# A change to a kernel

A Trainium2 kernel in raw Bass. Each change is traced through the code before it is run; then its result is given, and at the end why.

## The inputs

From the reference program:

~~~python
kernel_name = 'mk_gnn_ffn_d1_gnn_r8_8d9202'
~~~

The reference program's inputs, by name, type and shape:

~~~text
x: float32 [6250, 256]
src: int32 [206250]
dst: int32 [206250]
L0_gnn_W: float32 [256, 256]
L0_gnn_b: float32 [256]
L0_gnn_prelu_a: float32 [256]
L0_ffn_Wr: float32 [256, 8]
L0_ffn_br: float32 [8]
L0_ffn_W1: float32 [8, 256, 512]
L0_ffn_b1: float32 [8, 512]
L0_ffn_W2: float32 [8, 512, 256]
L0_ffn_b2: float32 [8, 256]
L0_ffn_gamma: float32 [256]
L0_ffn_beta: float32 [256]
~~~

## The kernel

This version passes the check below. Parts that the changes do not touch are left out, as marked.

~~~python
import itertools
from contextlib import ExitStack
import concourse.bass as bass
from concourse import mybir
ALU = mybir.AluOpType
ACT = mybir.ActivationFunctionType
AXX = mybir.AxisListType.X
F32 = mybir.dt.float32
F32R = mybir.dt.float32r
BF16 = mybir.dt.bfloat16
I32 = mybir.dt.int32
U32 = mybir.dt.uint32
ds = bass.ds
P = 128
# ... lines 15 to 22 left out
ROWS = GROUPS * CPG
STEPS = 4
SG = GROUPS // STEPS
SC = SG * CPG
PAIR = 2
# ... lines 28 to 30 left out
U = 9
# ... lines 32 to 40 stand in the diff
def padded_edges(E):
    return P * edge_columns(E) + max(P * U, P * GCH, edge_columns(E))
def gnn_ffn_kernel(nc, a, out, E):
    x, src, dst, pairs = a["x"], a["src"], a["dst"], a["pairs"]
    N, D = out.shape
    NX, _, F = a["W1"].shape
    T = -(-N // P)
    REST = N - (T - 1) * P
    KD, KF = D // P, F // P
# ... lines 50 to 56 left out
    WIN = [(lo * T, hi * T) for lo, hi in WINDOWS]
# ... lines 58 to 67 left out
    GT = 3
# ... lines 69 to 74 left out
    assert COUNT_AT + GROUPS == T
    assert FIX_ENDS[-1] == HELD and FIX_ENDS[HELD - 1] < FIRST
    ROOT = float(D) ** 0.5
    WARM = (12, 12, 8)
    CF = TOP_K * KF
    GATHERED = list(range(GFROM, T - 3, GSTEP))
    DENSE = [d for d in range(T) if d not in GATHERED]
# ... lines 82 to 93 stand in the diff
        return [m * GCH + j for j in range(lo, hi) if j < GCH]
    def followers(i, s):
        return [n + RING for n in chunks(i, s) if n + RING < NGATH * GCH] if i < ND else []
    assert T % 4 == 1 and T == NG * GT + 1 and NG % 2 == 0
    assert T * P << POS_BITS < 1 << 24 and COLS % SEGS == 0 and SEG <= 256 and SEGS * USED % SC == 0
    assert HSTEPS % 2 == 0 and STEPS % 2 == 0 and KEYS <= 512 and MID <= 256
    assert CUTS == (WINDOWS[0][0], WINDOWS[1][0], WINDOWS[0][1], WINDOWS[2][0], WINDOWS[1][1], WINDOWS[2][1]) and CUTS[0] == 0 and CUTS[-1] == GN
    x1_dram = nc.dram_tensor("x1_dram", (T * P, D), F32, kind="Internal").ap()
    h_table = nc.dram_tensor("h_table", (T * P, 2 * D), F32, kind="Internal").ap()
    with ExitStack() as ctx:
        def sb(name, shape, dt=F32):
            return ctx.enter_context(nc.sbuf_tensor(name, shape, dt))
        def sem(name):
            return ctx.enter_context(nc.semaphore(name))
# ... lines 108 to 114 left out
        ones = sb("ones", [P, P])
        zero = sb("zero", [P, P])
        dinv = sb("dinv", [P, T])
        eps = sb("eps", [P, 1])
        neg_half = sb("neg_half", [P, 1])
        bias_bc = sb("bias_bc", [P, D])
# ... lines 121 to 153 left out
        scale = sb("scale", [P, T])
        mvb = sb("mvb", [P, 2])
        mean = sb("mean", [P, T])
        sd = sb("sd", [P, T])
        sd1 = sb("sd1", [P, T])
        rstd = sb("rstd", [P, T])
        shift = sb("shift", [P, T])
        stats = sb("stats", [P, 6])
# ... lines 162 to 169 stand in the diff
        route = sb("route", [1, 12, NX])
        route_ix = sb("route_ix", [1, 8], U32)
        zmean = sb("zmean", [P, KD])
# ... lines 173 to 179 left out
        RING_AT = TAB_AT - RING * (2 * D + P) * WORD - 2 * GCH * 2 * WORD - 64
# ... lines 181 to 199 left out
        W = room("W", [P, KD, D + 1])
        below = room("below", [P, NCUT, ROWS])
        before = room("before", [T, NCUT, T])
# ... lines 203 to 270 left out
        banks = [ctx.enter_context(nc.psum_tensor(f"bank{i}", [P, 512], F32)) for i in range(8)]
        h_ps, turn_ps, deg = banks[0:2], banks[2:4], banks[4]
        cum_ps, off_ps, flag_ps = banks[5], banks[6], banks[7]
        adj_ps, acc, zsum, rt_ps = banks[0:SG], banks[4:6], banks[6], banks[7]
        first_ps = banks[4:7]
        acc_row = banks[6]
# ... lines 277 to 330 left out
        row_in = [sem(f"row_in{u}") for u in range(RING)]
# ... lines 332 to 340 left out
        bank_ready = sem("bank_ready")
# ... lines 342 to 351 stand in the diff
        zacc_clear = sem("zacc_clear")
        zsum_done = sem("zsum_done")
# ... lines 354 to 367 left out
        zsum_ready = sem("zsum_ready")
# ... lines 369 to 373 left out
        b1_ready = sem("b1_ready")
# ... lines 375 to 381 stand in the diff
        z_made = sem("z_made")
# ... lines 383 to 399 left out
        EPI = 8
# ... lines 401 to 406 left out
        def hold(eng, semaphore, value):
            eng.wait_ge(semaphore, value)
            if not isinstance(value, int):
                eng.sem_inc(held, 1)
        def tile_landed(d):
# ... lines 412 to 420 stand in the diff
            return tab[:, t, 0:D]
# ... lines 422 to 425 left out
        def tab_made(eng):
            eng.wait_ge(lo_made, T - HELD)
            eng.wait_ge(lo_fixed, HELD)
        def is_dense(eng):
            eng.wait_ge(flag_ready, 1)
            return eng.value_load(flag[0:1, 0:1], min_val=0, max_val=EDGES + CPG * T * ROWS + T) == 0
        def by_runs(eng):
            eng.wait_ge(runs_flag_ready, 1)
# ... lines 434 to 449 left out
        def _(sp):
# ... lines 451 to 461 left out
            def load_late():
                sp.dma_start(b1_rows[:, :], a["b1"].rearrange("e (k p) -> (e k) p", p=P)).then_inc(late_in, 16)
                for buf, name in ((gamma_bc, "gamma"), (beta_bc, "beta")):
                    sp.dma_start(buf[:, :], a[name].rearrange("(o n) -> o n", o=1).to_broadcast([P, D])).then_inc(late_in, 16)
            def load_list(m):
                at = sp.value_load(starts[0:1, GATHERED[m]:GATHERED[m] + 1], min_val=0, max_val=2 * EDGES)
                sp.dma_start(lists[:, m % 2, :, :], pairs.rearrange("e s -> (e s)")[ds(at, 2 * P * GCH)].rearrange("(p c s) -> p c s", c=GCH, s=2)).then_inc(list_in[m % 2], 16)
            with sp.If(is_dense(sp)):
                for lo, hi in TABLE_PARTS:
                    if lo < HELD:
                        sp.wait_ge(lo_fixed, hi)
                    else:
                        sp.wait_ge(lo_made, hi - HELD)
                    sp.dma_start(h_table[lo * P:hi * P, :].rearrange("(t p) d -> p t d", p=P), tab[:, lo:hi, :].bitcast(F32)).then_inc(h_kept, 16)
                sp.wait_ge(starts_ready, 1)
                tab_made(sp)
# ... lines 478 to 484 stand in the diff
                        sp.dma_start(xin[:, d % 2, :], x[(d + 2) * P:(d + 3) * P, :]).then_inc(tile_by_sp[d % 2], 16)
                    if d in GATHERED[:NGATH - 2]:
                        m = GATHERED.index(d)
                        sp.wait_ge(row_used, (m + 1) * GCH)
                        load_list(m + 2)
                    if d == GATHERED[-1]:
                        sp.wait_ge(row_used, NGATH * GCH)
                        load_late()
                for d in (T - 2, T - 1):
                    landed, value = x1_landed(d)
                    sp.wait_ge(landed, value)
                sp.sem_inc(x1_out, T)
# ... lines 497 to 528 left out
        def _(pool):
# ... lines 530 to 544 left out
            for buf, value in ((order[:, :], 0.0), (zero[:, :], 0.0), (before[:, :, :], 1.0),
                               (below[:, :, :], 1.0), (neg_half[:, :], -0.5)):
                g.memset(buf, value).then_inc(consts, 1)
# ... lines 548 to 552 left out
            for i, node in enumerate(CUTS):
                cols = below[:, i, :].rearrange("p (j g) -> p j g", j=CPG)
                g.affine_select(out=cols, in_=cols, compare_op=ALU.is_gt, fill=0.0, base=node,
# ... lines 556 to 578 stand in the diff
                    g.dma_start(x1f[:, k, :, :], x1_group(k, GT)).then_inc(x1_in[k], 16)
            with pool.If(is_dense(pool)):
                def load_edges(i):
                    k = i % 2
                    pool.wait_ge(raw_free, i + 1)
                    g.tensor_copy(edge_ix[k][:, :], starts[:, DENSE[i]:DENSE[i] + 1]).then_inc(edge_ix_ready, 1)
# ... lines 585 to 594 left out
                def gather(n):
                    m, c, u = n // GCH, n % GCH, n % RING
                    if n == 0:
                        pool.wait_ge(h_kept, 16 * len(TABLE_PARTS))
                    if c == 0:
                        pool.wait_ge(list_in[m % 2], m // 2 * 16 + 16)
                    if n >= RING:
                        pool.wait_ge(row_used, n - RING + 1)
                    g.indirect_dma_start(
                        out=row[:, u, :].bitcast(F32), out_offset=None, in_=h_table,
                        in_offset=bass.IndirectOffsetOnAxis(ap=lists[:, m % 2, c, 0:1], axis=0),
                        bounds_check=T * P - 1).then_inc(row_in[u], 16)
                def ends(i):
                    d = DENSE[i]
                    if i + 4 < ND:
# ... lines 610 to 631 stand in the diff
                            load_tile(d + 2, d % 2)
                        landed, value = x1_landed(d)
                        pool.wait_ge(landed, value)
# ... lines 635 to 641 left out
                add_loop(1)
                for i in range(ND):
                    ends(i)
                pool.wait_ge(acc_ready, T)
                load_x1()
            with pool.Else():
                tab_made(pool)
                for buf, pattern, m in ((gpos, [[RANGE, NRANGE]], COLS), (block_node, [[P, T]], 0), (batch_starts, [[BATCH, MAXB]], 0)):
# ... lines 650 to 652 left out
                def gathers(d, nodes):
                    load_tile(d, 0)
                    _, n, first = block_edges(pool, d)
                    with pool.Fori(0, n) as j:
                        b = first + j
                        for h, (lo, hi) in enumerate(PARTS):
                            pool.wait_ge(src_in[h], (b + 1) * 16)
                            for u in range(lo, hi):
                                hold(pool, slot_free, b * U + (u + 1))
                                g.indirect_dma_start(
# ... lines 663 to 669 stand in the diff
                with pool.Fori(0, T - 1) as d:
                    gathers(d, P)
                gathers(T - 1, REST)
                pool.wait_ge(acc_ready, T)
                pool.wait_ge(x1_out, T + 2)
                load_x1()
            def bc(row, n):
                return row[:, :].rearrange("p (o d) -> p o d", o=1).to_broadcast([P, n, D])
            def prepare(gr, k, n, ahead):
                hold(pool, done, gr * (2 * GT) + 2 * GT)
                hold(pool, z_made, gr * GT + n)
                g.tensor_tensor(zb[:, k, 0:n, :], zf[:, k, 0:n, :], bc(b2w, n), ALU.add).then_inc(prep, 1)
# ... lines 682 to 712 left out
        def _(dve):
# ... lines 714 to 895 left out
            def x1_sum(d, sums):
# ... lines 897 to 915 stand in the diff
                    landed, value = tile_landed(d)
                    dve.wait_ge(landed, value)
# ... lines 918 to 935 stand in the diff
                    source, target = raw[:, k, :, 0], raw[:, k, :, 1]
# ... lines 937 to 940 left out
                    v.scalar_tensor_tensor(out=place_row[:, :], in0=blk_i[:, :], scalar=float(-P), in1=source, op0=ALU.mult, op1=ALU.add).then_inc(decoded, 1)
                    v.scalar_tensor_tensor(out=wide[:, :], in0=target, scalar=float(T), in1=blk_i[:, :], op0=ALU.mult, op1=ALU.add).then_inc(decoded, 1)
                    dve.wait_ge(decoded, b * 4 + 4)
                    dve.sem_inc(raw_free, 1)
                    v.tensor_scalar(key_row[:, :], wide[:, :], first_key[:, DENSE[b]:DENSE[b] + 1], float(MID), ALU.add, ALU.min).then_inc(decoded, 1)
# ... lines 946 to 953 left out
                def key_rows(b, k, s, j):
                    lo, hi = WIN[j]
# ... lines 956 to 964 left out
                def hot_rows(i, s):
                    for n in chunks(i, s):
                        m, c, u = n // GCH, n % GCH, n % RING
                        if c == 0:
                            dve.wait_ge(list_in[m % 2], m // 2 * 16 + 16)
                            v.tensor_scalar(own_dst[:, :], lists[:, m % 2, :, 1], float(-P * GATHERED[m]), None, ALU.add).then_inc(own_dst_made, 1)
                            dve.wait_ge(own_dst_made, m + 1)
                        if n >= RING:
                            dve.wait_ge(row_used, n - RING + 1)
                        v.tensor_scalar(hot_row[:, u, :], iota[:, :], own_dst[:, c:c + 1], None, ALU.is_equal).then_inc(hot_row_made, 1)
                def rows_of(b):
                    k = b % 2
                    d = DENSE[b - 2]
                    beside = b > 2 and d - 1 in GATHERED
                    hot_step(b, k, 0)
                    if b + 1 < ND:
                        decode(b + 1)
# ... lines 982 to 988 stand in the diff
                    hot_rows(b - 1, 2)
                    hot_step(b, k, 2)
                    if beside:
                        x1_stats(d - 1, (d - 1) % 2, 0)
                    elif b > 1:
                        x1_sum(d, acc[k])
# ... lines 995 to 1001 stand in the diff
                among = pro[0]
# ... lines 1003 to 1005 left out
                for s in range(STEPS):
# ... lines 1007 to 1012 left out
# ... lines 1013 to 1038 stand in the diff
                last_tiles({})
# ... lines 1040 to 1047 left out
                def over_blocks(r):
                    return r[:, :].rearrange("p (o g) -> p o g", o=1).to_broadcast(shape)
                node_b = block_node[:, :].rearrange("p (t o) -> p t o", o=1).to_broadcast(shape)
# ... lines 1051 to 1084 left out
                dve.sem_inc(table_ready, 1)
                with dve.Fori(0, T) as d:
                    _, n, first = block_edges(dve, d)
                    with dve.Fori(0, n) as j:
# ... lines 1089 to 1091 left out
                        v.tensor_scalar(dst_loc[:, :], dst_ix[:, :], block_node[:, ds(d, 1)], None, ALU.subtract).then_inc(loc_ready, 1)
                        dve.wait_ge(loc_ready, b + 1)
                        dve.sem_inc(dst_free, 1)
                        for u in range(U):
                            dve.wait_ge(slot_free, b * U + (u + 1))
# ... lines 1097 to 1105 stand in the diff
                ins.then_inc(rt, 1)
# ... lines 1107 to 1112 left out
            dve.wait_ge(zsum_ready, 1)
            rstep(v.tensor_scalar(zmean[:, :], zsum[:, 0:KD], 1.0 / N, None, ALU.mult))
            dve.wait_ge(rt_pe, 1)
            rstep(v.scalar_tensor_tensor(out=row(0), in0=rt_ps[0:1, 0:NX], scalar=-1.0, in1=br[:, :], op0=ALU.mult, op1=ALU.subtract))
# ... lines 1117 to 1227 left out
        @block.scalar
# ... lines 1229 to 1235 stand in the diff
            s.activation(sd1[:, 0:1], eps[:, :], ACT.Sqrt)
            act.wait_ge(rise_made, 1)
            s.activation(unused_rise[:, :], rise[:, :], ACT.Relu, scale=-1.0, accum_out=fall[:, :]).then_inc(fall_made, 1)
            def keep_xT(t):
# ... lines 1240 to 1242 left out
                s.copy(xT[t % 4], turn_ps[t % 2][:, 0:D]).then_inc(xT_kept, 1)
            def keep_h(t):
                act.wait_ge(h_made, t + 1)
                if t < HELD:
                    s.copy(y_tab[:, t, D - 1:2 * D], h_ps[t % 2][:, 0:D + 1]).then_inc(y_kept, 1)
# ... lines 1248 to 1257 left out
            def tile_step(t, then=None):
# ... lines 1259 to 1270 left out
                if t == ROOT_AT:
                    act.wait_ge(deg_kept, 1)
                    s.activation(sd[:, :], deg_sb[:, :], ACT.Sqrt, bias=ones[:, 0:1]).then_inc(root_made, 1)
                    act.wait_ge(root_in, 1)
                    s.activation(sd1[:, 0:FIRST], scale[:, 0:FIRST], ACT.Sqrt).then_inc(root_made, 1)
                if t == KEY_AT:
                    act.wait_ge(iota_made, 3)
                    s.copy(iota_key[:, :, :], iota_wide[:, :].rearrange("p (n o) -> p n o", o=1).to_broadcast([P, KEYS, PAIR])).then_inc(key_made, 1)
# ... lines 1279 to 1281 left out
                tile_step(t)
# ... lines 1283 to 1296 stand in the diff
                    s.copy(turned[:, k, :, :].rearrange("p v r -> p (v r)"), edge_ps).then_inc(turned_kept, 1)
                def keep_counts(b, k, s_):
                    for j in range(SG):
                        act.wait_ge(bank_ready, b * (STEPS * SG) + (s_ * SG + j + 1 + 2 * SG))
                        at = (s_ * SG + j) * GN
                        s.copy(adj[k][:, :].rearrange("p (q n) -> p q n", n=P)[:, :, at:at + GN],
                               adj_ps[j][:, 0:KEYS].rearrange("p (n q) -> p q n", q=T)).then_inc(bank_kept, 1)
                def keep_first(i):
                    act.wait_ge(bank_ready, i + 1 + 2 * SG)
                    s.copy(adj[0][:, :].rearrange("p (q n) -> p q n", n=P)[:, :, i * GN:(i + 1) * GN],
                           first_ps[i % 3][:, 0:KEYS].rearrange("p (n q) -> p q n", q=T)).then_inc(bank_kept, 1)
                def counts(b):
                    k = b % 2
                    d = DENSE[b - 2]
# ... lines 1311 to 1324 stand in the diff
                            deviation(d - 1)
# ... lines 1326 to 1328 left out
                keep_edges(1, 1)
# ... lines 1330 to 1345 stand in the diff
                             accum_out=route[0:1, 8, total_at:total_at + 1]).then_inc(rt_act, 1)
            def normalise_again(g, k, n, loaded, first=0):
# ... lines 1348 to 1350 left out
                for m in range(first, n):
                    t = g * GT + m
                    s.activation(zf[:, k, m, :], x1f[:, k, m, :], ACT.Identity, scale=rstd[:, ds(t, 1)], bias=shift[:, ds(t, 1)]).then_inc(z_made, 1)
            def keep_z(g, k, n):
                act.wait_ge(z_turned, g + 3)
                for q in range(KD):
                    s.copy(zTh[:, k, q, 0:n], zt_ps[q][:, 0:n]).then_inc(zh_kept, 1)
            def gelus(g, k, n, tiles):
                for c in tiles:
# ... lines 1360 to 1363 left out
                    s.activation(gh[:, k, c, 0:n], h1_ps[c % 4][:, 0:n], ACT.Gelu, bias=bias).then_inc(g_made, 1)
# ... lines 1365 to 1371 stand in the diff
            exponents(2, 10, 9, TOP_K, route[0:1, 9, 0:1], 6)
# ... lines 1373 to 1375 left out
            for k in range(TOP_K):
                act.wait_ge(w1_in[k], 16)
                s.copy(W1h[:, k, :, :], W1e[:, k, :, :]).then_inc(w_split, 1)
# ... lines 1379 to 1399 left out
        def _(pe):
            mm = nc.tensor.matmul
# ... lines 1402 to 1409 left out
            for q in range(KD):
                last = mm(cum_ps[:, 0:D], ones[:, :], W[:, q, 1:D + 1], start=(q == 0), stop=(q == KD - 1))
            last.then_inc(w_mean, 1)
            def turn_x(t):
# ... lines 1414 to 1418 left out
                for q in range(KD):
                    last = nc.tensor.transpose(turn_ps[t % 2][:, q * P:(q + 1) * P], xs[:, t, q * P:(q + 1) * P], ident[:, :])
                last.then_inc(x_turned, 1)
            def make_h(t):
# ... lines 1423 to 1427 left out
                for q in range(KD):
                    last = mm(h_ps[t % 2][:, 0:D + 1], xT[t % 4][:, q * P:(q + 1) * P], W[:, q, :], start=(q == 0), stop=(q == KD - 1))
# ... lines 1430 to 1444 left out
            with pe.If(by_runs(pe)):
                for c in range(RSTEPS):
                    k = c % 2
                    pe.wait_ge(ones_ready, c * 2 + 2)
                    for q in range(SC):
                        last = mm(deg[:, 0:T], hot_src[:, k, :, q], hot_run[k][:, q // PAIR, :, q % PAIR],
# ... lines 1451 to 1455 left out
            with pe.Else():
                pe.wait_ge(consts, N_CONSTS)
                mm(deg[:, 0:T], zero[:, :], zero[:, 0:T], start=True, stop=True)
                def count(c, k):
                    pe.wait_ge(ones_ready, c * 2 + 2)
                    for q in range(SC):
                        last = mm(deg[:, 0:T], hot_src[:, k, :, q], hot_blk[k][:, :, q], start=False, stop=True, skip_group_check=True)
# ... lines 1463 to 1476 left out
            for i in range(NCUT):
                last = mm(off_ps[0:ROWS, i * T:(i + 1) * T], below[:, i, :], deg_sb[:, :], start=False, stop=True, skip_group_check=True)
            last.then_inc(off_made, 1)
            tiles(at + 1, at + 4)
            pe.wait_ge(lost_made, 2)
            mm(flag_ps[0:1, 0:1], unsorted[:, :], ones[:, 0:1], start=True, stop=False)
            mm(flag_ps[0:1, 0:1], over_wide[:, :], ones[0:1, 0:1], start=False, stop=False)
            mm(flag_ps[0:1, 0:1], lost[:, :], ones[0:ROWS, 0:1], start=False, stop=True).then_inc(flag_made, 1)
            tiles(at + 4, SPLIT)
            pe.wait_ge(weights_in, N_WEIGHTS)
            def logits():
                pe.wait_ge(rt, 1)
# ... lines 1489 to 1494 stand in the diff
            pe.wait_ge(flag_ready, 1)
            with pe.If(is_dense(pe)):
                def turn_edges(b, first=False):
# ... lines 1498 to 1500 left out
                    for i, row in enumerate((place_row, key_row)):
                        last = mm(edge_ps[:, i * ROWS:(i + 1) * ROWS], row[:, :], order[:, :], start=True, stop=True)
                    last.then_inc(edges_turned, 1)
                def count_edges(b, s):
                    kk = s % 2
                    pe.wait_ge(hot_ready, b * ((1 + CPG) * STEPS) + (1 + CPG) * (s + 1))
                    for g in range(SG):
                        pe.wait_ge(bank_kept, b * (STEPS * SG) + (s * SG + g + 1))
                        for j, (lo, hi) in enumerate(WIN):
                            last = mm(adj_ps[g][:, lo:hi], hot_src[:, kk, :, j * SG + g], hot_win[kk][j][:, g // PAIR, :, g % PAIR],
                                      start=(j == 0), stop=True, skip_group_check=True)
                        last.then_inc(bank_ready, 1)
                def count_first(i):
# ... lines 1514 to 1517 left out
                    for j, (lo, hi) in enumerate(WIN):
                        last = mm(first_ps[i % 3][:, lo:hi], hot_src[:, s % 2, :, j * SG + g], hot_win[s % 2][j][:, g // PAIR, :, g % PAIR],
                                  start=(j == 0), stop=True, skip_group_check=True)
                    last.then_inc(bank_ready, 1)
                def add_rows(k, lo, hi):
                    for q in range(lo, hi):
                        last = mm(acc[k][:, :], adj[k][:, q * P:(q + 1) * P], tab[:, q, :], start=(q == 0), stop=(q == T - 1), skip_group_check=True)
                    if hi == T:
                        last.then_inc(acc_ready, 1)
                cuts = [T * s // STEPS for s in range(STEPS + 1)]
                def add_gathered(i, s):
                    m, lo, hi = items(i, s)
                    for j in range(lo, hi):
                        n = m * GCH + j
# ... lines 1532 to 1538 stand in the diff
                            mm(acc_row[:, :], hot_row[:, n % RING, :], row[:, n % RING, :], start=(j == 0), stop=False, skip_group_check=True).then_inc(row_used, 1)
                        else:
                            mm(acc_row[:, :], ident_r[:, :], tab[:, GATHERED[m], :], start=False, stop=True, skip_group_check=True).then_inc(acc_ready, 1)
                def window(i):
                    k = i % 2
                    for s in range(STEPS):
                        if i and i + 1 < ND:
                            count_edges(i + 1, s)
                        if s == 1 and i and i + 2 < ND:
                            turn_edges(i + 2)
# ... lines 1549 to 1557 stand in the diff
                                turn_edges(2)
# ... lines 1559 to 1566 left out
                for i in range(ND):
# ... lines 1568 to 1580 stand in the diff
                tiles(SPLIT, T)
# ... lines 1582 to 1584 left out
                for k in range(2):
                    last = nc.tensor.transpose(lim_ps[k][0:T, 0:P], lim[:, k, :], ident[:, :])
                last.then_inc(lim_turned, 1)
                pe.wait_ge(g_pro, G_SPAN)
                for k, (col, mat) in enumerate(((0, ident[0:T, 0:T]), (3, ident[0:T, 0:T]), (3, before[:, 0, :]))):
                    last = mm(table_ps[k], span[:, col:col + 1], mat, start=True, stop=True)
                last.then_inc(table_made, 1)
# ... lines 1592 to 1599 stand in the diff
                        for u in range(U):
                            pe.wait_ge(onehot_ready, b * U + (u + 1 + U))
                            pe.wait_ge(rows_in[u], (b + 1) * 16)
                            mm(acc[0][:, :], onehot[:, u, :], rows[:, u, :], start=False, stop=True, skip_group_check=True).then_inc(slot_free, 1)
# ... lines 1604 to 1612 stand in the diff
                pe.wait_ge(zh_kept, g * KD + KD)
                pe.wait_ge(zl_kept, g * KD + KD)
                for m in range(n):
                    for q in range(KD):
                        last = nc.tensor.transpose(zt_ps[q][:, m * P:(m + 1) * P], zf[:, k, m, q * P:(q + 1) * P], ident[:, :])
                last.then_inc(z_turned, 1)
            def hidden(g, k, n):
                pe.wait_ge(zl_kept, g * KD + 2 * KD)
                for e in range(TOP_K):
                    pe.wait_ge(w_split, e + 1)
                    for f in range(KF):
# ... lines 1624 to 1626 left out
                        for i, (w, z, q) in enumerate(terms):
                            if f == 0 and i == 2 * KD:
                                pe.wait_ge(rt, ROUTE_WTS + 1 + e)
                            last = mm(h1_ps[c % 4][:, 0:n], w[:, e, q, f * P:(f + 1) * P], z[:, k, q, 0:n],
                                      start=(i == 0), stop=(i == len(terms) - 1))
                        last.then_inc(h1_made, 1)
            def output(g, k, n, between=None):
                pe.wait_ge(rt, ROUTE_END)
                pe.wait_ge(gl_made, g * CF + (CF + 2))
                for m in range(n):
# ... lines 1637 to 1640 left out
                    for i, (x_, w, c) in enumerate(terms):
                        last = mm(y_ps[(k * GT + m) % 2][:, 0:D], x_[:, k, c, m * P:(m + 1) * P], w[:, c // KF, c % KF, :],
# ... lines 1643 to 1697 left out
~~~

## The check

Each version is built for the chip and then run in the instruction-level simulator with its race detector on. The run must end, and the outputs must be finite and agree with the reference within bounds. A version can fail by a data race, a semaphore race, a deadlock, NaN or inf, wrong values, a read of memory that it has not written, or a refusal by the build. The simulator fills memory that was never written with NaN and refuses most reads of bytes that still belong to an earlier tile.

## Change 1, to the kernel above

~~~diff
--- before.py
+++ after.py
@@ -32,9 +32,9 @@
 PARTS = ((0, 3), (3, 6), (6, 9))
 RANGE = 48
 GCH = 35
-GFROM, GSTEP = 10, 7
-GWIN = GSTEP - 2
-RING = 7
+GFROM, GSTEP = 5, 5
+GWIN = GSTEP - 1
+RING = 8
 def edge_columns(E):
     assert RANGE % (2 * SC) == 0
     return -(-(-(-E // P)) // RANGE) * RANGE
@@ -82,12 +82,13 @@
     ND, NGATH, ITEMS = len(DENSE), len(GATHERED), GCH + 1
     BY_SP = 8
     TABLE_PARTS = ((0, 8), (HELD, 32), (8, 16), (32, 40), (16, HELD), (40, T))
-    assert ND % 2 == 1 and DENSE[ND - 3:] == [T - 3, T - 2, T - 1] and BY_SP % 2 == 0 and GFROM - GWIN > 4
+    LAST = (ND - 1) % 2
+    assert DENSE[ND - 3:] == [T - 3, T - 2, T - 1] and BY_SP % 2 == 0 and GFROM > GWIN
     def items(i, s):
         for m, d in enumerate(GATHERED):
-            q = (DENSE[i] - (d - GWIN)) * STEPS + s
-            if 0 <= q < GWIN * STEPS:
-                return m, q * ITEMS // (GWIN * STEPS), (q + 1) * ITEMS // (GWIN * STEPS)
+            q = (i - DENSE.index(d + 1) + GWIN - 1) * STEPS + s
+            if 0 < q < GWIN * STEPS:
+                return m, (q - 1) * ITEMS // (GWIN * STEPS - 1), q * ITEMS // (GWIN * STEPS - 1)
         return 0, 0, 0
     def chunks(i, s):
         m, lo, hi = items(i, s)
@@ -162,8 +163,7 @@
         xin = sb("xin", [P, 2, D])
         x1 = sb("x1", [P, 2, D])
         zst = sb("zst", [P, 2, D])
-        low = sb("low", [P, D])
-        low_b = sb("low_b", [P, D])
+        shift_sum = sb("shift_sum", [P, 1])
         zacc = sb("zacc", [P, D])
         agg = sb("agg", [P, D])
         neg = sb("neg", [P, D])
@@ -342,10 +342,9 @@
         bank_kept = sem("bank_kept")
         loop_added = sem("loop_added")
         acc_ready = sem("acc_ready")
-        low_kept = sem("low_kept")
-        low_biased = sem("low_biased")
         epi = sem("epi")
         sd2_made = sem("sd2_made")
+        z_scaled = sem("z_scaled")
         tile_in = [sem(f"tile_in{k}") for k in range(2)]
         x1_stored = [sem(f"x1_stored{k}") for k in range(2)]
         x1_out = sem("x1_out")
@@ -375,7 +374,6 @@
         b2_in = [sem(f"b2_in{k}") for k in range(TOP_K)]
         x1b_first = sem("x1b_first")
         w2_in = [sem(f"w2_in{k}") for k in range(TOP_K)]
-        last_low = sem("last_low")
         w_split = sem("w_split")
         x1_in = [sem(f"x1_in{k}") for k in range(2)]
         shift_ready = sem("shift_ready")
@@ -412,9 +410,8 @@
             return (tile_by_sp[d % 2], (d - BY_SP) // 2 * 16 + 16) if d >= BY_SP else (tile_in[d % 2], d // 2 * 16 + 16)
         def x1_landed(d):
             return (x1_by_sp[d % 2], (d - BY_SP) // 2 * 16 + 16) if d >= BY_SP else (x1_stored[d % 2], d // 2 * 16 + 16)
-        def low_free(eng, d):
-            eng.wait_ge(low_kept, d + 3)
-            eng.wait_ge(epi, d * EPI + (2 * EPI + 1))
+        def sums_free(eng, d):
+            eng.wait_ge(epi, d * EPI + (2 * EPI + 2))
         def tile(buf, t):
             return buf[:, ds(t, 1), :].rearrange("p o d -> p (o d)")
         def high_part(t):
@@ -478,7 +475,7 @@
                 for m in range(2):
                     load_list(m)
                 for d in range(BY_SP - 2, T):
-                    sp.wait_ge(epi, d * EPI + (2 * EPI + 4))
+                    sp.wait_ge(epi, d * EPI + (2 * EPI + 5))
                     if d >= BY_SP:
                         sp.dma_start(x1_dram[d * P:(d + 1) * P, :], x1[:, d % 2, :]).then_inc(x1_by_sp[d % 2], 16)
                     if d + 2 < T:
@@ -556,23 +553,18 @@
                                 pattern=[[0, CPG], [GN, GROUPS]], channel_multiplier=-1).then_inc(consts, 1)
             def load_tile(d, k):
                 g.dma_start(xin[:, k, :], x[ds(d * P, P), :]).then_inc(tile_in[k], 16)
-            pool.sem_inc(low_biased, 1)
             pool.sem_inc(zsum_done, 2)
             g.memset(zacc[:, :], 0.0).then_inc(zacc_clear, 1)
             pool.wait_ge(zacc_clear, 1)
-            def add_bias(d):
-                hold(pool, low_kept, d + 3)
-                pool.wait_ge(epi, d * EPI + (EPI + 1))
-                g.tensor_tensor(low_b[:, :], low[:, :], bias_bc[:, :], ALU.add).then_inc(low_biased, 1)
             def store_x1(d, k):
-                hold(pool, epi, d * EPI + (2 * EPI + 4))
+                hold(pool, epi, d * EPI + (2 * EPI + 5))
                 g.dma_start(x1_dram[ds(d * P, P), :], x1[:, k, :]).then_inc(x1_stored[k], 16)
             def finish_x1(k, stored):
                 hold(pool, x1_stored[k], stored)
                 pool.sem_inc(x1_out, 1)
             def add_z(d, k, n):
                 hold(pool, zsum_done, d + 2)
-                pool.wait_ge(epi, d * EPI + 3 * EPI)
+                pool.wait_ge(z_scaled, d + 1)
                 g.tensor_tensor(zacc[0:n, :], zacc[0:n, :], zst[0:n, k, :], ALU.add).then_inc(zsum_done, 1)
             def load_x1():
                 for k in range(2):
@@ -610,22 +602,21 @@
                         load_edges(i + 4)
                     for n in followers(i, STEPS - 1):
                         gather(n)
-                    if d < T - 1:
-                        add_bias(d)
+                    beside = d - 1 in GATHERED
+                    for n in followers(i + 1, 0):
+                        gather(n)
                     if d:
-                        add_z(d - 1, (d - 1) % 2, P)
-                    for s in range(STEPS - 1):
+                        add_z(d - 1 - beside, (d - 1 - beside) % 2, P)
+                    for s in range(1, STEPS - 1):
                         for n in followers(i + 1, s):
                             gather(n)
-                    if d == GFROM - GWIN - 2:
+                    if beside:
+                        add_z(d - 1, (d - 1) % 2, P)
+                    if d == GFROM - GWIN - 1:
                         for n in range(RING):
                             gather(n)
-                    if d + 1 in GATHERED:
-                        add_bias(d + 1)
                     if i + 2 < ND:
                         add_loop(i + 2)
-                    if d + 1 in GATHERED:
-                        add_z(d, d % 2, P)
                     if d < BY_SP:
                         store_x1(d, d % 2)
                         if d + 2 < BY_SP:
@@ -663,7 +654,6 @@
                                     out=rows[:, u, :], out_offset=None, in_=h_table,
                                     in_offset=bass.IndirectOffsetOnAxis(ap=src_ix[h][:, u - lo:u - lo + 1], axis=0),
                                     bounds_check=T * P - 1).then_inc(rows_in[u], 16)
-                    add_bias(d)
                     store_x1(d, 0)
                     finish_x1(0, d * 16 + 16)
                     add_z(d, 0, nodes)
@@ -897,19 +887,20 @@
                 e = d * EPI + 2 * EPI
                 dve.wait_ge(epi, e)
                 dve.wait_ge(acc_ready, d + 1)
-                dve.wait_ge(low_biased, d + 2)
-                v.scalar_tensor_tensor(out=agg[:, :], in0=sums[:, 0:D], scalar=dinv[:, ds(d, 1)], in1=low_b[:, :],
+                v.scalar_tensor_tensor(out=neg[:, :], in0=sums[:, D:2 * D], scalar=dinv[:, ds(d, 1)], in1=bias_bc[:, :],
                                        op0=ALU.mult, op1=ALU.add).then_inc(epi, 1)
-                x1_slope(e)
-            def x1_slope(e):
                 dve.wait_ge(epi, e + 1)
+                v.scalar_tensor_tensor(out=agg[:, :], in0=sums[:, 0:D], scalar=dinv[:, ds(d, 1)], in1=neg[:, :],
+                                       op0=ALU.mult, op1=ALU.add).then_inc(epi, 1)
+                dve.wait_ge(epi, e + 2)
                 v.scalar_tensor_tensor(out=neg[:, :], in0=agg[:, :], scalar=0.0, in1=slope_bc[:, :], op0=ALU.min, op1=ALU.mult).then_inc(epi, 1)
-                dve.wait_ge(epi, e + 2)
+                dve.wait_ge(epi, e + 3)
                 v.scalar_tensor_tensor(out=agg[:, :], in0=agg[:, :], scalar=0.0, in1=neg[:, :], op0=ALU.max, op1=ALU.add).then_inc(epi, 1)
             def x1_stats(d, k, alone):
                 e = d * EPI + 2 * EPI
-                dve.wait_ge(epi, e + 3)
+                dve.wait_ge(epi, e + 4)
                 if alone:
+                    dve.wait_ge(z_scaled, d)
                     dve.wait_ge(tile_in[k], d * 16 + 16)
                     dve.wait_ge(x1_out, d + 2)
                 else:
@@ -918,18 +909,21 @@
                     if d >= 2:
                         landed, value = x1_landed(d - 2)
                         dve.wait_ge(landed, value)
+                        dve.wait_ge(z_scaled, d - 1)
                 v.tensor_tensor(x1[:, k, :], xin[:, k, :], agg[:, :], ALU.add).then_inc(epi, 1)
-                hold(dve, epi, e + 4)
+                hold(dve, epi, e + 5)
                 v.bn_stats(stats[:, :], x1[:, k, :]).then_inc(epi, 1)
-                hold(dve, epi, e + 5)
+                hold(dve, epi, e + 6)
                 v.bn_aggr(mvb[:, :], stats[:, :]).then_inc(epi, 1)
-            def x1_norm(d, k, alone):
-                e = d * EPI + 2 * EPI
+            def x1_norm(d):
                 hold(dve, sd2_made, d * 2 + 2)
                 v.reciprocal(rstd[:, ds(d, 1)], sd[:, 0:1]).then_inc(epi, 1)
-                dve.wait_ge(epi, e + 7)
-                dve.wait_ge(zsum_done, d + (1 + alone))
-                v.tensor_scalar(zst[:, k, :], x1[:, k, :], mvb[:, 0:1], rstd[:, ds(d, 1)], ALU.subtract, ALU.mult).then_inc(epi, 1)
+            def shifts(lo, hi, means):
+                dve.wait_ge(epi, (hi + 1) * EPI)
+                v.scalar_tensor_tensor(out=shift[:, lo:hi], in0=means, scalar=-1.0, in1=rstd[:, lo:hi], op0=ALU.mult, op1=ALU.mult).then_inc(shift_ready, 1)
+            def shift_total():
+                dve.wait_ge(shift_ready, 1)
+                v.tensor_reduce(shift_sum[:, :], shift[:, 0:T - 1], AXX, ALU.add).then_inc(shift_ready, 1)
             with dve.If(is_dense(dve)):
                 def decode(b):
                     k = b % 2
@@ -982,7 +976,7 @@
                     hot_rows(b - 1, 0)
                     hot_step(b, k, 1)
                     if b > 2:
-                        x1_norm(DENSE[b - 3], DENSE[b - 3] % 2, 0)
+                        x1_norm(DENSE[b - 3])
                     if beside:
                         x1_sum(d - 1, acc_row)
                     hot_rows(b - 1, 1)
@@ -995,7 +989,7 @@
                     hot_rows(b - 1, 3)
                     hot_step(b, k, 3)
                     if beside:
-                        x1_norm(d - 1, (d - 1) % 2, 0)
+                        x1_norm(d - 1)
                         x1_sum(d, acc[k])
                     if b > 1:
                         x1_stats(d, d % 2, 0)
@@ -1013,26 +1007,17 @@
                 v.tensor_copy(ident_r[:, :], ident[:, :]).then_inc(consts, 1)
                 for b in range(1, ND):
                     rows_of(b)
-                x1_norm(T - 3, 0, 0)
-                x1_sum(T - 2, acc[1])
-                x1_stats(T - 2, 1, 0)
-                x1_norm(T - 2, 1, 0)
-                e = (T - 1) * EPI + 2 * EPI
-                dve.wait_ge(epi, e)
-                dve.wait_ge(acc_ready, T)
-                v.scalar_tensor_tensor(out=neg[:, :], in0=acc[0][:, D:2 * D], scalar=dinv[:, T - 1:T], in1=bias_bc[:, :],
-                                       op0=ALU.mult, op1=ALU.add).then_inc(last_low, 1)
-                dve.wait_ge(last_low, 1)
-                v.scalar_tensor_tensor(out=agg[:, :], in0=acc[0][:, 0:D], scalar=dinv[:, T - 1:T], in1=neg[:, :],
-                                       op0=ALU.mult, op1=ALU.add).then_inc(epi, 1)
-                x1_slope(e)
-                x1_stats(T - 1, 0, 0)
+                x1_norm(T - 3)
+                x1_sum(T - 2, acc[1 - LAST])
+                x1_stats(T - 2, (T - 2) % 2, 0)
+                x1_norm(T - 2)
+                shifts(0, T - 1, mean[:, 0:T - 1])
+                shift_total()
+                x1_sum(T - 1, acc[LAST])
+                x1_stats(T - 1, (T - 1) % 2, 0)
                 dve.wait_ge(sd2_made, (T - 1) * 2 + 1)
                 v.reciprocal(rstd[:, T - 1:T], sd[:, 0:1]).then_inc(epi, 1)
-                dve.wait_ge(epi, e + 7)
-                dve.wait_ge(zsum_done, T)
-                v.tensor_scalar(zst[:, 0, :], x1[:, 0, :], mvb[:, 0:1], rstd[:, T - 1:T], ALU.subtract, ALU.mult).then_inc(epi, 1)
-                dve.wait_ge(sd2_made, (T - 1) * 2 + 2)
+                shifts(T - 1, T, mvb[:, 0:1])
             with dve.Else():
                 pro[0] = among
                 last_scales()
@@ -1097,9 +1082,10 @@
                             v.tensor_scalar(onehot[:, u, :], iota[:, :], dst_loc[:, u:u + 1], None, ALU.is_equal).then_inc(onehot_ready, 1)
                     x1_sum(d, acc[0])
                     x1_stats(d, 0, 1)
-                    x1_norm(d, 0, 1)
-            dve.wait_ge(epi, (T + 2) * EPI)
-            v.scalar_tensor_tensor(out=shift[:, :], in0=mean[:, :], scalar=-1.0, in1=rstd[:, :], op0=ALU.mult, op1=ALU.mult).then_inc(shift_ready, 1)
+                    x1_norm(d)
+                shifts(0, T - 1, mean[:, 0:T - 1])
+                shift_total()
+                shifts(T - 1, T, mean[:, T - 1:T])
             rs = [0]
             def rstep(ins):
                 rs[0] += 1
@@ -1229,7 +1215,6 @@
         def _(act):
             s = nc.scalar
             act.sem_inc(bank_kept, SG)
-            act.sem_inc(low_kept, 2)
             act.sem_inc(zh_kept, KD)
             act.sem_inc(g_made, 8)
             act.wait_ge(first_consts, N_FIRST)
@@ -1283,14 +1268,14 @@
             def last_tiles(between):
                 for t in range(SPLIT, T):
                     tile_step(t, between.get(t))
-            def keep_low(d, sums):
-                act.wait_ge(acc_ready, d + 1)
-                act.wait_ge(low_biased, d + 1)
-                s.activation(low[:, :], sums[:, D:2 * D], ACT.Copy, scale=dinv[:, ds(d, 1)]).then_inc(low_kept, 1)
             def deviation(d):
-                act.wait_ge(epi, d * EPI + (2 * EPI + 6))
+                act.wait_ge(epi, d * EPI + (2 * EPI + 7))
                 s.copy(mean[:, ds(d, 1)], mvb[:, 0:1]).then_inc(sd2_made, 1)
                 s.activation(sd[:, 0:1], mvb[:, 1:2], ACT.Sqrt, bias=eps[:, :]).then_inc(sd2_made, 1)
+            def scale_z(d, k, alone=0):
+                act.wait_ge(epi, d * EPI + 3 * EPI)
+                act.wait_ge(zsum_done, d + (1 + alone))
+                s.activation(zst[:, k, :], x1[:, k, :], ACT.Copy, scale=rstd[:, ds(d, 1)]).then_inc(z_scaled, 1)
             with act.If(is_dense(act)):
                 def keep_edges(b, k):
                     act.wait_ge(edges_turned, b + 2)
@@ -1311,14 +1296,12 @@
                     beside = b > 2 and d - 1 in GATHERED
                     if b > 2:
                         deviation(DENSE[b - 3])
-                    if beside:
-                        keep_low(d - 1, acc_row)
-                    elif b > 1:
-                        keep_low(d, acc[k])
                     for s_ in range(STEPS):
                         keep_counts(b, k, s_)
-                        if s_ == 0 and beside:
-                            keep_low(d, acc[k])
+                        if s_ == 0 and b > 2:
+                            scale_z(DENSE[b - 3], DENSE[b - 3] % 2)
+                        if s_ == 2 and beside:
+                            scale_z(d - 1, (d - 1) % 2)
                         if s_ == 1 and b + 1 < ND:
                             keep_edges(b + 1, 1 - k)
                         if s_ == 1 and beside:
@@ -1330,16 +1313,16 @@
                 for b in range(1, ND):
                     counts(b)
                 deviation(T - 3)
-                keep_low(T - 2, acc[1])
+                scale_z(T - 3, (T - 3) % 2)
                 deviation(T - 2)
-                act.wait_ge(epi, (T - 1) * EPI + (2 * EPI + 6))
+                scale_z(T - 2, (T - 2) % 2)
+                act.wait_ge(epi, (T - 1) * EPI + (2 * EPI + 7))
                 s.activation(sd[:, 0:1], mvb[:, 1:2], ACT.Sqrt, bias=eps[:, :]).then_inc(sd2_made, 1)
-                s.copy(mean[:, T - 1:T], mvb[:, 0:1]).then_inc(sd2_made, 1)
             with act.Else():
                 last_tiles({})
                 with act.Fori(0, T) as d:
-                    keep_low(d, acc[0])
                     deviation(d)
+                    scale_z(d, 0, 1)
             def exponents(i, out, in_, n, least, total_at):
                 act.wait_ge(rt, ROUTE_EXP[i])
                 s.activation(route[0:1, out, 0:n], route[0:1, in_, 0:n], ACT.Exp, bias=least, scale=-1.0,
@@ -1365,7 +1348,7 @@
                     act.wait_ge(gl_made, g * CF + (c + 1))
                     s.activation(gf[:, c % 2, 0:n], h1_ps[c % 4][:, 0:n], ACT.Gelu, bias=bias).then_inc(g_made, 1)
             exponents(0, 10, 0, NX, route[0:1, 8, 0:1], 1)
-            act.wait_ge(shift_ready, 1)
+            act.wait_ge(shift_ready, 3)
             normalise_again(0, 0, GT - 1, 16)
             exponents(1, 6, 5, NX, route[0:1, 8, 3:4], 4)
             normalise_again(0, 0, GT, 16, GT - 1)
@@ -1489,6 +1472,13 @@
                 for q in range(KD):
                     last = mm(rt_ps[0:1, 0:NX], zmean[:, q:q + 1], Wr[:, q, :], start=(q == 0), stop=(q == KD - 1))
                 last.then_inc(rt_pe, 1)
+            def zacc_sums():
+                mm(zsum[:, 0:KD], ones[:, :], shift_sum[:, :].to_broadcast([P, KD]), start=True, stop=True, skip_group_check=True)
+                for q in range(KD):
+                    mm(zsum[:, q:q + 1], zacc[:, q * P:(q + 1) * P], ones[:, 0:1], start=False, stop=True, skip_group_check=True)
+            def last_shift():
+                pe.wait_ge(shift_ready, 3)
+                mm(zsum[:, 0:KD], ones[0:REST, :], shift[0:REST, T - 1:T].to_broadcast([REST, KD]), start=False, stop=True, skip_group_check=True).then_inc(zsum_ready, 1)
             def stay_warm(n):
                 for _ in range(n):
                     mm(banks[2][:, :], hot_src[:, 0, :, 0], hot_key[:, 0, 0:512], start=True, stop=True)
@@ -1532,7 +1522,7 @@
                         if j == 0 and m == 0:
                             pe.wait_ge(consts, N_CONSTS + 1)
                         if j == 0 and m:
-                            low_free(pe, GATHERED[m - 1])
+                            sums_free(pe, GATHERED[m - 1])
                         if j < GCH:
                             pe.wait_ge(hot_row_made, n + 1)
                             pe.wait_ge(row_in[n % RING], n // RING * 16 + 16)
@@ -1549,9 +1539,9 @@
                         if s == 0:
                             pe.wait_ge(loop_added, i + 1)
                             if i > 1:
-                                low_free(pe, DENSE[i - 2])
+                                sums_free(pe, DENSE[i - 2])
+                        add_gathered(i, s)
                         add_rows(k, cuts[s], cuts[s + 1])
-                        add_gathered(i, s)
                         if i == 0:
                             count_edges(1, s)
                             if s == 1:
@@ -1568,13 +1558,12 @@
                     window(i)
                 stay_warm(WARM[0])
                 pe.wait_ge(zsum_done, T + 1)
-                mm(zsum[:, 0:KD], zero[:, :], zero[:, 0:KD], start=True, stop=True, skip_group_check=True)
-                for q in range(KD):
-                    mm(zsum[:, q:q + 1], zacc[:, q * P:(q + 1) * P], ones[:, 0:1], start=False, stop=True, skip_group_check=True)
+                pe.wait_ge(shift_ready, 2)
+                zacc_sums()
                 pe.wait_ge(epi, (T + 2) * EPI)
                 for q in range(KD):
-                    last = mm(zsum[:, q:q + 1], zst[0:REST, 0, q * P:(q + 1) * P], ones[0:REST, 0:1], start=False, stop=True, skip_group_check=True)
-                last.then_inc(zsum_ready, 1)
+                    mm(zsum[:, q:q + 1], x1[0:REST, (T - 1) % 2, q * P:(q + 1) * P], rstd[0:REST, T - 1:T], start=False, stop=True, skip_group_check=True)
+                last_shift()
                 logits()
                 stay_warm(WARM[1])
             with pe.Else():
@@ -1592,8 +1581,7 @@
                 pe.wait_ge(table_ready, 1)
                 with pe.Fori(0, T) as d:
                     _, n, first = block_edges(pe, d)
-                    pe.wait_ge(low_kept, d + 2)
-                    pe.wait_ge(epi, d * EPI + EPI + 1)
+                    pe.wait_ge(epi, d * EPI + EPI + 2)
                     mm(acc[0][:, :], ident_r[:, :], tile(tab, d), start=True, stop=True)
                     with pe.Fori(0, n) as j:
                         b = first + j
@@ -1604,9 +1592,9 @@
                     pe.wait_ge(slot_free, (first + n + 1) * U)
                     pe.sem_inc(acc_ready, 1)
                 pe.wait_ge(zsum_done, T + 2)
-                for q in range(KD):
-                    last = mm(zsum[:, q:q + 1], zacc[:, q * P:(q + 1) * P], ones[:, 0:1], start=True, stop=True)
-                last.then_inc(zsum_ready, 1)
+                pe.wait_ge(shift_ready, 2)
+                zacc_sums()
+                last_shift()
                 logits()
             def turn_z(g, k, n):
                 pe.wait_ge(z_made, g * GT + n)
~~~

### Trace

1. Hunks in order.
 - Constants: `GFROM, GSTEP = 5, 5`, `GWIN` 4, `RING` 8.
 - `items` is re-indexed by dense position; `LAST` is added.
 - Buffers `low`, `low_b` go; `shift_sum` [P,1] arrives.
 - Semaphores `low_kept`, `low_biased`, `last_low` go; `z_scaled` arrives.
 - `low_free` becomes `sums_free`.
 - SP and Pool thresholds on `epi` rise by one; `add_bias` goes; `add_z` waits on `z_scaled`.
 - DVE: `x1_sum` reads both halves of the PSUM sums; `x1_norm` is only a reciprocal; `shifts` and `shift_total` are new.
 - ACT: `keep_low` goes; `scale_z` writes `zst`.
 - PE: `add_gathered` moves before `add_rows`; `zacc_sums` and `last_shift` write `zsum` (bank 6).

2. Sets. `T == NG * GT + 1`, `NG` even and `T % 4 == 1` allow T = 49, which suits `TABLE_PARTS` ending `(40, T)`. With 49, GATHERED = 5, 10, ..., 45 (9 tiles), ND = 40 and LAST = 1. DENSE ends 46, 47, 48, as the assert wants. `acc[1 - LAST]` = acc[0] is dense index 38 (tile 47) and acc[1] is index 39 (tile 48); window uses `k = i % 2`. The parity agrees.

3. Does `items` give every chunk once? For d = 5, `DENSE.index(6)` = 5, so q = (i-2)*4+s. Values 1..15 run from i = 2, s = 1 to i = 5, s = 3, splitting 36 items over 15 slots. For d = 10, index(11) = 9, covering i = 6..9. The windows are disjoint and the last slot reaches item 36.

4. Order of `acc_ready`. Tile 5 must make the sixth increment. At i = 5, s = 3, `add_gathered(i, s)` now precedes `add_rows(k, cuts[s], cuts[s + 1])`, so tile 5 increments before tile 6. Tile 4 (i = 4) came before both. The counts match `dve.wait_ge(acc_ready, d + 1)`.

5. Could acc_row be overwritten early? At i = 6, s = 1, PE waits `sums_free(5)`, epi >= 5*8+18 = 58. `x1_sum(5)` makes 57 by reading the high half and 58 by reading the low half, so both bank reads have ended. DVE reaches it in `rows_of(7)` after `hot_step(b, k, 1)`, which comes before `hot_rows(6, 1)`; it needs `x1_norm(4)`, hence `deviation(4)`, the first entry of ACT's `counts(7)`. No cycle appears there.

6. ACT blocking. In `counts(7)`, `scale_z(5)` sits after `keep_counts(7, 2)` and waits for the reciprocal of tile 5, placed after `hot_step(7, 3)`. That step reuses the buffer of step 1, so it needs `count_edges(7, 1)`, whose bank_kept threshold is met by `keep_counts(7, 0)`. ACT has already passed that. `scale_z(4)` needs zsum_done 5, adds of tiles 0..2 given the initial 2, which Pool makes in earlier `ends`. The chain is open-ended, not circular.

7. Does `x1` stay intact for `scale_z`? `x1_stats(d)` adds `dve.wait_ge(z_scaled, d - 1)`, so tile d-2 has been read. `zst[k]` is guarded by `zsum_done, d + 1`: tile d-2 was added. Both close. In the Else branch, `alone` gives z_scaled d and zsum_done d + 2, which serialise the single buffer.

8. Epi arithmetic. `x1_sum` makes 4 increments, `x1_stats` 3, `x1_norm` 1: still EPI = 8. Tile d starts at e = 8d+16 and ends at 8d+24 = (d+3)*EPI. All T tiles end at (T+2)*EPI, the value PE waits for in `pe.wait_ge(epi, (T + 2) * EPI)`. SP's new `2 * EPI + 5` is reached by the x1 add, the fifth; `deviation`'s +7 is bn_aggr. Those agree.

9. `shifts(lo, hi, means)` waits `dve.wait_ge(epi, (hi + 1) * EPI)`. Which tile does that cover? Its last column is hi-1, whose reciprocal ends at (hi-1+3)*EPI = (hi+2)*EPI. The wait is one whole tile short. The removed line waited `(T + 2) * EPI` for hi = T, confirming the formula.

10. Dense run with T = 49. `x1_norm(47)` issues `v.reciprocal(rstd[:, ds(d, 1)], sd[:, 0:1])`, raising epi from 399 to 400. Next on the same queue is `shifts(0, T - 1, mean[:, 0:T - 1])`, waiting for 49*8 = 392. That was already met when tile 46 finished, since `x1_sum(47)` waited for exactly 392. So the `scalar_tensor_tensor` reads rstd[:, 0:48], including column 47, with nothing ordering it after the reciprocal that writes column 47.

11. Might queue order close it? The Trainium skill's Vector engine page says the drain does not make a same-engine read-after-write safe; a semaphore, or one intervening DVE op, each remove the stale read that it measured. Nothing stands between. The wait on `sd2_made` inside `x1_norm` precedes the reciprocal, so it does not help. The kernel itself puts waits between dependent DVE operations, as in `hold(dve, epi, e + 6)`.

12. Second instance. After `x1_stats(T - 1, ...)`, the reciprocal of rstd[:, T-1:T] raises epi from 407 to 408; `shifts(T - 1, T, mvb[:, 0:1])` waits only 50*8 = 400. The same unordered read occurs on column 48. PE's own wait for 408 is right and does not order the DVE read.

13. Else branch. After the loop, `x1_stats(48)` held epi for e+6 = 406, so column 47 is ordered for the first `shifts`. The later call reads column 48; its reciprocal was queued before the first `shifts`, whose completion `shift_total` waits for. That leg leans on in-order completion and is weaker evidence than the dense one.

14. Means. In the dense path `mean[:, T-2]` comes from ACT's copy, `sd2_made` d*2+1; `x1_norm` waits d*2+2. Ordered. `mvb` for T-1 was waited on through `sd2_made`, which follows bn_aggr.

15. zsum. Start=True into columns 0:KD, then accumulating matmuls over the same columns; with z = x1*rstd + shift, the sum of shifts over partitions completes the mean. The values are right. REST rows use partitions from 0. `zacc_sums` waits `shift_ready` 2, which covers `shift_sum`. `shift_total` waits `shift_ready` 1 before reading. Space for the eighth ring slot cannot be summed, because RING_AT's region is partly left out.

16. Weighing. No hang or wrong formula was found. The unordered read of `rstd[:, T-2]` just after its write is present on every schedule of the dense branch, and a second one follows for column T-1. The forecast is that the race detector will report a data race on `rstd` between DVE's reciprocal and the first `shifts` instruction.

Verdict before the run: it fails with a data race (chance of passing: 6 in 100).

### Result

The version deadlocked.

~~~text
DeadlockException: Deadlock detected!
simulate(): machine quiescent with 11 timeline(s) still parked — deadlock:
  The program has branches, so an instruction said to be still to come may never run.
  Core 0: DVE is stuck at I-3837 (EventSemaphore, just before kernel.py:913): tile_in1 (Sem183) is 48 and must be >= 64. Everything found on this core that adds to it has run; PL I-843 (DMACopy, kernel.py:555) is the last in program order.
  Core 0: PE is stuck at I-11495 (EventSemaphore, just before kernel.py:1500): hot_ready (Sem174) is 144 and must be >= 148. DVE I-3845 (TensorTensor, kernel.py:945) would add 1, but comes 5 instructions after I-3837, where DVE is stuck; 495 more instructions would add to it.
  Core 0: PL is stuck at I-990 (DMACopy, kernel.py:561): epi (Sem179) is 76 and must be >= 77. DVE I-3838 (TensorTensor, kernel.py:913) would add 1, but comes 1 instruction after I-3837, where DVE is stuck; 339 more instructions would add to it.
  Core 0: SP is stuck at I-204 (DMACopy, kernel.py:482): epi 
~~~

## Trying a fix

DVE waits in `x1_stats(7)` for `tile_in1` at 7 // 2 * 16 + 16 = 64, but only tiles 1, 3 and 5 arrived (48). Pool's `ends` loads tile d + 2 and stores tile d only for dense d below `BY_SP`. `GFROM, GSTEP = 5, 5` makes tile 5 gathered, so nobody stores tile 5 or loads tile 7; SP starts at d = 6. Pool (epi 77 for tile 7) and PE wait behind DVE; SP's entry is cut. Every tile below `BY_SP` must be dense. `BY_SP = 4` gives tiles 4 and up to SP, whose loop covers gathered ones too, with no new wait inside Pool's order. Trace steps 9 to 12 found a separate fault: `shifts` waits one tile short, so its wait becomes `(hi + 2) * EPI`.

~~~diff
--- before.py
+++ after.py
@@ -81,5 +81,5 @@
     DENSE = [d for d in range(T) if d not in GATHERED]
     ND, NGATH, ITEMS = len(DENSE), len(GATHERED), GCH + 1
-    BY_SP = 8
+    BY_SP = 4
     TABLE_PARTS = ((0, 8), (HELD, 32), (8, 16), (32, 40), (16, HELD), (40, T))
     LAST = (ND - 1) % 2
@@ -920,5 +920,5 @@
                 v.reciprocal(rstd[:, ds(d, 1)], sd[:, 0:1]).then_inc(epi, 1)
             def shifts(lo, hi, means):
-                dve.wait_ge(epi, (hi + 1) * EPI)
+                dve.wait_ge(epi, (hi + 2) * EPI)
                 v.scalar_tensor_tensor(out=shift[:, lo:hi], in0=means, scalar=-1.0, in1=rstd[:, lo:hi], op0=ALU.mult, op1=ALU.mult).then_inc(shift_ready, 1)
             def shift_total():
~~~

Pool now owns tiles 0 to 3, all dense, and SP loads and stores 4 to 48, so tile 7 arrives and tile 5 is stored. `load_x1` reads tiles 4 and 5 after `acc_ready`; DVE's landing waits in `x1_stats(6)` and `x1_stats(7)` order those stores transitively. `shifts` waits 400 and 408, both reached. Left-out uses of `BY_SP` and faults hidden beyond the early stop remain the main risk, so success is likely but not certain. Chance of passing: 77 in 100.

The patched version passed the check.

The pass confirms that loads and stores now continue past tile 7. The longer `shifts` wait was not tested alone, and the patched version was not run on a chip. The patch cures the hang without extra order. SP now issues the loads of tiles 4 to 7. That `load_x1` reads tiles 4 and 5 was guessed from the left-out `x1_group`. The assert could also demand `GFROM >= BY_SP`.

## Why change 1 failed

A tile that Pool's dense walk skips must belong to SP, whose loop visits skipped tiles too. That needs `GFROM >= BY_SP`; before the change 10 lay above 8. `x1_landed(5)` would have been the next wait without a supplier. By the code, a chip would hang too (not run). Second rule: a wait on `epi` that is to cover the write of column hi - 1 of `rstd` must be for (hi + 2) * EPI, as the removed wait had it.

The trace in hindsight. No step followed `tile_in`. Step 2 listed 5 as gathered, and step 8 checked only thresholds: "SP's new `2 * EPI + 5` is reached by the x1 add". It assumed that every tile has a trip that loads and stores it. Setting `d = DENSE[i]` beside `if d < BY_SP:` would have shown the skipped trip. Step 16's "No hang or wrong formula was found" is therefore false, and it ranked first a fault that lies far behind tile 7.

The recount of steps 9 to 12 holds: 392 does not cover column 47. The Vector engine page of the Trainium skill says that the drain does not make such a read safe. The failing run never reached it, and the patched version waits for 400 and 408. In step 13's Else leg two Vector instructions stood between write and read, and that page reports one enough; the patched wait covers that leg as well.

To carry over. When a change moves the tiles that a loop skips, list for each early tile which trip on which engine loads it and which stores it, especially where a constant such as `BY_SP` splits the work between a loop that skips tiles and one that does not.
